# A change to a kernel

A Trainium2 kernel in raw Bass. Each change is traced through the code before it is run; then its result is given, and at the end why.

## The inputs

From the reference program:

~~~python
kernel_name = 'mk_lm_tower_d1_tok_ids256_r4_776bfb'
~~~

The reference program's inputs, by name, type and shape:

~~~text
x: int32 [2, 2048]
L0_tok_token_W: float32 [128, 64]
L0_tok_pe: float32 [128, 64]
L0_attn_ln1_g: float32 [64]
L0_attn_ln1_b: float32 [64]
L0_attn_qkv_w: float32 [64, 192]
L0_attn_qkv_b: float32 [192]
L0_attn_bias_table: float32 [1023]
L0_attn_scale: float32 []
L0_attn_proj_w: float32 [64, 64]
L0_attn_proj_b: float32 [64]
L0_attn_ln2_g: float32 [64]
L0_attn_ln2_b: float32 [64]
L0_ffn_Wg: float32 [64, 8]
L0_ffn_bg: float32 [8]
L0_ffn_bias: float32 [8]
L0_ffn_W1: float32 [8, 64, 128]
L0_ffn_b1: float32 [8, 128]
L0_ffn_W2: float32 [8, 128, 64]
L0_ffn_b2: float32 [8, 64]
~~~

## The kernel

This version passes the check below. Parts that the changes do not touch are left out, as marked.

~~~python
from contextlib import ExitStack
import concourse.bass as bass
from concourse import mybir
F32 = mybir.dt.float32
F16 = mybir.dt.float16
BF16 = mybir.dt.bfloat16
I32 = mybir.dt.int32
U32 = mybir.dt.uint32
ALU = mybir.AluOpType
ACT = mybir.ActivationFunctionType
AX = mybir.AxisListType
P = 128
VOCAB = 128
D = 64
SEQS, LEN = 2, 2048
ROWS = LEN // P
TABLE = 1023
FIRST = LEN // 2
SEP_ID, PAD_ID = 13, 1
SKIP_ID = 128
EXPERTS, HID = 8, 128
EPS = 1e-5
ABSENT = -1e30
ESCALE = 32768.0
XSCALE = 64.0
HSCALE = 32.0
YSCALE = HSCALE * XSCALE
TOE = 1408
TOE_FLAT = TOE - 1024
NQ = 4
HALF = NQ * P
JBLK = FIRST // P
GROUPS, SIX = 3, 6
BLOCKS = GROUPS * SIX
TRIO = 3
TRIOS = BLOCKS // TRIO
BY_POOL = 3
HSLOTS = 4
S0, S1, SK = 0, 128, 257
GW = 386
IDS = 257
W1W = EXPERTS * HID + EXPERTS
C_G2, C_B2, C_PB, C_GB, C_SC = 3 * D, 4 * D, 5 * D, 6 * D, 6 * D + 2 * EXPERTS
VECS = C_SC + 1
C_PROJ, C_G1, C_B1 = 3 * D, 4 * D, 4 * D + 1
QW = 4 * D + 2
def build(nc, x, token_w, vecs, qkv, bias_table, w1g, w2b1, b2, out):
    ids_dram = nc.dram_tensor("ids_scratch", (SEQS, LEN), BF16, kind="Internal").ap()
    with ExitStack() as ctx:
        def sb(name, shape, dt=F32):
            return ctx.enter_context(nc.sbuf_tensor(name, shape, dt))
        def sem(name):
            return ctx.enter_context(nc.semaphore(name))
        bank = [ctx.enter_context(nc.psum_tensor(f"bank{i}", [P, 512], F32)) for i in range(8)]
# ... lines 55 to 130 left out
        a_sb = sb("a_sb", [P, 2, HALF])
# ... lines 132 to 135 left out
        h_all = sb("h_all", [P, BLOCKS, D])
        fin_all = sb("fin_all", [P, BLOCKS, D])
# ... lines 138 to 147 left out
        var2 = sb("var2", [P, SIX])
# ... lines 149 to 162 left out
        comb = sb("comb", [P, 2, SIX, EXPERTS])
# ... lines 164 to 166 left out
        prod = sb("prod", [P, 2, EXPERTS, D])
        acc = sb("acc", [P, TRIO, D])
        fin_part = sb("fin_part", [P, 3, 3, D], BF16)
# ... lines 170 to 175 left out
        s_dve = sem("s_dve")
# ... lines 177 to 214 left out
        s_m = sem("s_m")
        s_a = sem("s_a")
        s_asb = sem("s_asb")
        s_p = sem("s_p")
        s_sk = sem("s_sk")
        s_skp = sem("s_skp")
        s_skT = sem("s_skT")
        s_skTsb = sem("s_skTsb")
        s_u = sem("s_u")
        s_usq = sem("s_usq")
# ... lines 225 to 227 left out
        s_var2 = sem("s_var2")
        s_rs2 = sem("s_rs2")
# ... lines 230 to 237 left out
        s_hid = sem("s_hid")
        s_lo_d = sem("s_lo_d")
        s_lo_p = sem("s_lo_p")
        s_w2s = sem("s_w2s")
        s_y = sem("s_y")
        s_prod = sem("s_prod")
        s_fin = sem("s_fin")
        s_fpart = sem("s_fpart")
        s_look = sem("s_look")
        s_looked = sem("s_looked")
        s_out = sem("s_out")
        def bcast(ap, shape, axis):
            return ap.unsqueeze(axis).to_broadcast(shape)
        def tile_s(t):
            return 1 - t // 2, t % 2
        LO_DVE = (3, 5)
        LO_POOL = tuple(e for e in range(EXPERTS) if e not in LO_DVE)
        def wait_lo(eng, n):
            k, e = n // EXPERTS, n % EXPERTS
            if e in LO_DVE:
                eng.wait_ge(s_lo_d, len(LO_DVE) * k + LO_DVE.index(e) + 1)
            else:
                eng.wait_ge(s_lo_p, len(LO_POOL) * k + LO_POOL.index(e) + 1)
        def low_part(eng, k, e):
            n = EXPERTS * k + e
            eng.wait_ge(s_hid, n + 1)
            if k >= 2:
                eng.wait_ge(s_y, TRIO * (k - 1))
            return eng.tensor_tensor(hid_lo[:, k % 2, e, :], hid[:, n % HSLOTS, :], hid_hi[:, k % 2, e, :], ALU.subtract)
        M_BANK = [7, 0, 2, 1]
        A_BANK = [5, 6]
        Y_BANK = [6, 7]
        bank5h = bank[5].bitcast(F16)
        LOGITS = bank[5][:, 448:448 + SIX * EXPERTS]
        class Chain:
            def __init__(self, eng, s):
                self.eng, self.s, self.n = eng, s, 0
            def link(self, ins):
                self.n += 1
                ins.then_inc(self.s, 1)
                self.eng.wait_ge(self.s, self.n)
        block = ctx.enter_context(nc.Block())
        @block.sync
        def _(sp):
            sp.dma_start(ids_i[:], x.rearrange("s (r p) -> r s p", p=P)).then_inc(loads["ids"], 16)
            sp.dma_start(vec[:], vecs.partition_broadcast(P)).then_inc(loads["vecs"], 16)
            sp.dma_start(table_all[:], bias_table[0:TABLE].partition_broadcast(P)).then_inc(loads["table"], 16)
            sp.wait_ge(s_ids, 1)
            sp.dma_start(ids_dram.rearrange("s (r p) -> r s p", p=P), ids_b[:]).then_inc(loads["scratch"], 16)
            sp.dma_start(hankel[:], bass.AP(bias_table.tensor, 0, [[1, P], [1, 1024]])).then_inc(loads["hankel"], 16)
            sp.wait_ge(loads["scratch"], 16)
            sp.dma_start(ids_all[:, 0:SEQS * LEN],
                         ids_dram.rearrange("s n -> (s n)").partition_broadcast(P)).then_inc(loads["ids_all"], 16)
            sp.dma_start(w1_sb[:], w1g).then_inc(loads["w1"], 16)
            sp.dma_start(b2_row[:], b2).then_inc(loads["b2"], 16)
            sp.dma_start(w2_sb[:], w2b1).then_inc(loads["w2"], 16)
            sp.wait_ge(s_b2p, 1)
            sp.dma_start(b2_k[:], b2_part[:]).then_inc(loads["b2_k"], 16)
            stores = 0
            def store(dst, src):
                sp.dma_start(dst, src).then_inc(s_out, 16)
            def rows_of(s, b, n):
                r0 = FIRST + P * (b - (2 if s else 10))
                return out[s, r0:r0 + P * n, :].rearrange("(b p) d -> p b d", p=P)
            for k in range(TRIOS):
                sp.wait_ge(s_fin, k + 1)
                b = TRIO * k
                if k == 0:
                    store(out[1, FIRST + 1:FIRST + P, :], fin_all[1:P, 2, :])
                elif b < 10 < b + TRIO:
                    store(rows_of(1, b, 10 - b), fin_all[:, b:10, :])
                    store(rows_of(0, 10, b + TRIO - 10), fin_all[:, 10:b + TRIO, :])
                    stores += 1
                else:
                    store(rows_of(int(b < 10), b, TRIO), fin_all[:, b:b + TRIO, :])
                stores += 1
                if k == 4:
                    for s in range(SEQS):
                        sp.wait_ge(s_looked, s + 1)
                        store(out[s, 0:FIRST, :].rearrange("(n p) d -> p n d", p=P), looked[:, s, :, :])
                    sp.wait_ge(s_looked, 3)
                    store(out[1, FIRST:FIRST + 1, :], looked1[:])
                    stores += 3
            sp.wait_ge(s_out, 16 * stores)
        @block.gpsimd
        def _(pool):
# ... lines 324 to 339 left out
            for c in range(BY_POOL):
                pool.tensor_scalar(oneh_j[:, c, :], iota_h[:], id_col[:, c:c + 1], 0.0, ALU.is_equal, ALU.add).then_inc(s_onejp, 1)
            def parts(src, dst, left):
                link(pool.tensor_copy(dst(0), src))
                link(pool.tensor_tensor(left, src, dst(0), ALU.subtract))
                link(pool.tensor_copy(dst(1), left))
                link(pool.tensor_tensor(left, left, dst(1), ALU.subtract))
                return pool.tensor_copy(dst(2), left)
            rest3 = rest[:].rearrange("p (s d) -> p s d", d=D)
            pool.wait_ge(s_hv, 1)
            link(pool.tensor_tensor(hb[:], hv, bcast(vec[:, C_B2:C_B2 + D], [P, 3, D], 1), ALU.add))
            parts(hb[:], lambda i: h_part[:, i], rest3).then_inc(s_hb, 1)
            pool.wait_ge(loads["w1"], 16)
            link(pool.tensor_scalar(w1_sb[:], w1_sb[:], XSCALE, 0.0, ALU.mult, ALU.add))
            link(pool.tensor_copy(w1_hi[:], w1_sb[:]))
            pool.tensor_tensor(w1_lo[:], w1_sb[:], w1_hi[:], ALU.subtract).then_inc(s_w1s, 1)
            pool.wait_ge(s_vp, 2)
            pool.wait_ge(s_absent, 1)
            for s in range(SEQS):
                pool.tensor_scalar(vh[:, s, :], vp[:, s, :], cnt_half[:, s, 2:3], 0.0, ALU.mult, ALU.add)
            link(pool.tensor_scalar(vh_skip[:], vp[0:1, 2, :], sk_half[0:1, 2:3], 0.0, ALU.mult, ALU.add))
            pool.tensor_tensor(v_sel[:], ident[0:NQ, 0:NQ].unsqueeze(2).to_broadcast([NQ, NQ, D + 1]),
                               bcast(vp[0:NQ, 2, :], [NQ, NQ, D + 1], 1), ALU.mult).then_inc(s_vh, 1)
            pool.wait_ge(loads["w2"], 16)
            pool.tensor_scalar(b1_col[:], w2_sb[:, EXPERTS * D:], HSCALE, 0.0, ALU.mult, ALU.add)
            w2 = w2_sb[:, 0:EXPERTS * D]
            link(pool.tensor_scalar(w2, w2, XSCALE, 0.0, ALU.mult, ALU.add))
            link(pool.tensor_copy(w2_hi[:], w2))
            pool.tensor_tensor(w2_lo[:], w2, w2_hi[:], ALU.subtract).then_inc(s_w2s, 1)
            def rsqrt1(g):
                pool.wait_ge(s_var1, g + 1)
                pool.tensor_tensor(rs1[:], var1[:], neghalf[:, 0:SIX], ALU.pow).then_inc(s_rs1, 1)
            def rsqrt2(g):
                pool.wait_ge(s_var2, g + 1)
                pool.tensor_tensor(rs2[:], var2[:], neghalf[:, 0:SIX], ALU.pow).then_inc(s_rs2, 1)
            rsqrt1(0)
            rsqrt2(0)
            for k in range(TRIOS):
                for e in LO_POOL:
                    low_part(pool, k, e).then_inc(s_lo_p, 1)
                    if (k, e) in ((0, 4), (2, 4)):
                        rsqrt1(k // 2 + 1)
                    if (k, e) in ((1, 0), (3, 0)):
                        rsqrt2(k // 2 + 1)
                if k == 2:
                    pool.wait_ge(s_fin, 1)
                    parts(fin_all[:, 0:3, :], lambda i: fin_part[:, i], rest3).then_inc(s_fpart, 1)
        @block.scalar
        def _(act):
            act.dma_start(w_tok[:], token_w).then_inc(loads["w_tok"], 16)
            act.dma_start(qkv_sb[:], qkv).then_inc(loads["qkv"], 16)
            act.preload_act_table(ACT.Exp)
            act.wait_ge(s_hT, 1)
            act.wait_ge(loads["qkv"], 16)
            act.activation(hvT[0:D, :], bank[2][0:D, 0:IDS], ACT.Identity, bias=qkv_sb[0:D, C_B1:C_B1 + 1],
                           scale=qkv_sb[0:D, C_G1:C_G1 + 1]).then_inc(s_hTsb, 1)
# ... lines 396 to 398 left out
            act.wait_ge(s_qkv, 1)
            act.copy(qT[:], bank[3][0:D, 0:IDS]).then_inc(s_qsb, 1)
            for s in range(SEQS):
                act.wait_ge(s_onet, s + 1)
                act.activation(oneh_junk[:, FIRST * s:FIRST * (s + 1) + s], oneh_t[:, LEN * s + FIRST:LEN * (s + 1) + s],
                               ACT.Copy, accum_out=cnt_late[:, s:s + 1]).then_inc(s_cntlate, 1)
            act.wait_ge(s_qkv, 3)
            act.copy(vT[:], bank[5][0:D, 0:IDS]).then_inc(s_qsb, 1)
            act.wait_ge(s_gmax, 1)
            for n, (a, b) in enumerate(((S0, S1), (S1, SK), (SK, GW))):
                act.activation(eg[:, a:b], bank[6][:, a:b], ACT.Exp, bias=gmax[:, n:n + 1]).then_inc(s_eg, 1)
            act.wait_ge(s_egT, 1)
            act.copy(egT[:, 0:2, :], bank[3][:, 0:2 * P].rearrange("p (s d) -> p s d", d=P))
            act.copy(egT[0:1, 2, :], bank[3][0:1, 2 * P:3 * P]).then_inc(s_egTsb, 1)
            def squares(g):
                act.wait_ge(s_u, g + 1)
                if g >= 1:
                    act.wait_ge(s_var1, g)
                act.activation(usq[:], bank[3][:, 0:SIX * (D + 1)].rearrange("p (b d) -> p b d", d=D + 1)[:, :, 0:D],
                               ACT.Square).then_inc(s_usq, 1)
            for t in range(4):
                act.wait_ge(s_a, t + 1)
                if t >= 2:
                    act.wait_ge(s_p, t - 1)
                act.copy(a_sb[:, t % 2, :], bank[A_BANK[t % 2]][:, :]).then_inc(s_asb, 1)
                if t == 0:
                    squares(0)
            act.wait_ge(s_w2s, 1)
            for k in range(TRIOS):
                g = k // 2
                if k % 2 == 0:
                    act.wait_ge(s_xT, g + 1)
                    act.copy(xT[:, g % 2, :], bank5h[:, 0:SIX * P]).then_inc(s_xTsb, 1)
                for e in range(EXPERTS):
                    n = EXPERTS * k + e
                    act.wait_ge(s_z, n + 1)
                    if n >= HSLOTS:
                        wait_lo(act, n - HSLOTS)
                    if k >= 2:
                        act.wait_ge(s_y, TRIO * (k - 1))
                    for dst in (hid[:, n % HSLOTS, :], hid_hi[:, k % 2, e, :]):
                        ins = act.activation(dst, bank[n % 3][:, 0:TRIO * P], ACT.Relu, bias=b1_col[:, e:e + 1],
                                             scale=HSCALE / (XSCALE * XSCALE))
                    ins.then_inc(s_hid, 1)
                    if k % 2 == 0 and e == 0:
                        act.wait_ge(s_gd, g + 1)
                        act.activation(ge[:], gd[:], ACT.Exp).then_inc(s_ge, 1)
                    if k in (0, 2) and e == 3:
                        squares(g + 1)
                    if k == 5 and e in (4, 6, 7):
                        n = (4, 6, 7).index(e)
                        act.wait_ge(s_look, n + 1)
                        if n < 2:
                            act.copy(looked[:, n, :, :], bank[5][:, :].rearrange("p (n d) -> p n d", d=D)).then_inc(s_looked, 1)
                        else:
                            act.copy(looked1[:], bank[5][0:1, 0:D]).then_inc(s_looked, 1)
        @block.vector
        def _(dve):
            ch = Chain(dve, s_dve)
# ... lines 458 to 477 left out
            dve.wait_ge(s_hv, 1)
            def row_stats(src, stats, means, var, n, mul, add, signal):
                for i in range(n):
                    ins = dve.bn_stats(stats[:, i, :], src[:, i, :])
                link(ins)
                for i in range(n):
                    ins = dve.bn_aggr(means[:, i, :], stats[:, i, :])
                link(ins)
                dve.tensor_scalar(var[:], means[:, :, 1], mul, add, ALU.mult, ALU.add).then_inc(signal, 1)
            def centre(dst, src, means, n):
                return dve.tensor_tensor(dst, src, means[:, :, 0].unsqueeze(2).to_broadcast([P, n, D]), ALU.subtract)
            def rescale(dst, src, rs, n):
                return dve.tensor_tensor(dst, src, rs[:].unsqueeze(2).to_broadcast([P, n, D]), ALU.mult)
            row_stats(hv, vstat, vmv, vvar, 3, 1.0, EPS, s_vvar)
# ... lines 492 to 514 left out
            def one_hot_cols(a, b):
                return dve.tensor_scalar(oneh_t[:, a:b], ids_all[:, a:b], iota_p[:, 0:1], None, ALU.is_equal)
# ... lines 517 to 522 left out
            dve.tensor_copy(toe_hi[:, 0:TOE_FLAT], toe_hi[:, TOE_FLAT:TOE_FLAT + 1].to_broadcast([P, TOE_FLAT]))
            dve.tensor_copy(toe_lo[:, 0:TOE_FLAT], toe_lo[:, TOE_FLAT:TOE_FLAT + 1].to_broadcast([P, TOE_FLAT])).then_inc(s_toe, 1)
            dve.wait_ge(s_qkv, 2)
            dve.tensor_copy(kT[:], bank[4][0:D, 0:IDS]).then_inc(s_ksb, 1)
# ... lines 527 to 556 left out
            dve.wait_ge(s_vp, 1)
            link(dve.tensor_reduce(vsum[:], vp[:, :, 0:D], AX.X, ALU.add))
            link(dve.tensor_scalar(vmean[:], vsum[:], 1.0 / D, None, ALU.mult))
            dve.tensor_tensor(vp[:, :, 0:D], vp[:, :, 0:D], vmean[:].unsqueeze(2).to_broadcast([P, 3, D]),
                              ALU.subtract).then_inc(s_vp, 1)
            dve.wait_ge(s_eg, 3)
            link(dve.tensor_scalar(eg_hi[:], eg[:], ESCALE, None, ALU.mult))
            dve.scalar_tensor_tensor(eg_lo[:], eg[:], ESCALE, eg_hi[:], ALU.mult, ALU.subtract).then_inc(s_egs, 1)
            dve.wait_ge(loads["b2"], 16)
            link(dve.tensor_scalar(b2_row[:], b2_row[:], YSCALE, None, ALU.mult))
            link(dve.tensor_copy(b2_part[:, 0], b2_row[:]))
            link(dve.tensor_tensor(b2_rest[:], b2_row[:], b2_part[:, 0], ALU.subtract))
            link(dve.tensor_copy(b2_part[:, 1], b2_rest[:]))
            link(dve.tensor_tensor(b2_rest[:], b2_rest[:], b2_part[:, 1], ALU.subtract))
            dve.tensor_copy(b2_part[:, 2], b2_rest[:]).then_inc(s_b2p, 1)
            def key_part(t):
                s, half = tile_s(t)
                dve.wait_ge(s_m, t + 1)
                dve.wait_ge(s_asb, t + 1)
                dve.scalar_tensor_tensor(pT[:, t, :], bank[M_BANK[t]][:, :], flat_w[:, s, half:half + 1],
                                         a_sb[:, t % 2, :], ALU.add, ALU.mult).then_inc(s_p, 1)
            U = bank[3][:, 0:SIX * (D + 1)].rearrange("p (b d) -> p b d", d=D + 1)
            H = bank[4][:, 0:SIX * D].rearrange("p (b d) -> p b d", d=D)
            def rows_a(g):
                dve.wait_ge(s_usq, g + 1)
                link(dve.tensor_copy(dens[:], U[:, :, D]))
                dve.scalar_tensor_tensor(deps[:], dens[:], EPS, dens[:], ALU.mult, ALU.mult)
                link(dve.tensor_reduce(uss[:], usq[:], AX.X, ALU.add))
                dve.scalar_tensor_tensor(var1[:], uss[:], 1.0 / D, deps[:], ALU.mult, ALU.add).then_inc(s_var1, 1)
            def rows_b(g):
                hg = h_all[:, SIX * g:SIX * (g + 1), :]
                dve.wait_ge(s_rs1, g + 1)
                link(rescale(on[:], U[:, :, 0:D], rs1, SIX))
                link(dve.tensor_tensor(og[:], on[:], bcast(vec[:, C_G2:C_G2 + D], [P, SIX, D], 1), ALU.mult))
                dve.tensor_tensor(hg, og[:], H, ALU.add).then_inc(s_h2, 1)
                dve.wait_ge(s_h2, g + 1)
                row_stats(hg, stat, mv, var2, SIX, 1.0 / (XSCALE * XSCALE), EPS / (XSCALE * XSCALE), s_var2)
                link(centre(xc[:], hg, mv, SIX))
            def rows_c(g):
                dve.wait_ge(s_rs2, g + 1)
                link(rescale(xn[:], xc[:], rs2, SIX))
                if g >= 2:
                    dve.wait_ge(s_xT, g - 1)
                link(dve.tensor_copy(xs[:, g % 2, :, 0, :], xn[:]))
                dve.tensor_tensor(xs[:, g % 2, :, 1, :], xn[:], xs[:, g % 2, :, 0, :], ALU.subtract).then_inc(s_xs, 1)
            def choose_a(g):
                dve.wait_ge(s_lg, g + 1)
                dve.scalar_tensor_tensor(lg[:], LOGITS.rearrange("p (b e) -> p b e", e=EXPERTS),
                                         1.0 / (XSCALE * XSCALE), bcast(gb_sum[:, :], [P, SIX, EXPERTS], 1),
                                         ALU.mult, ALU.add).then_inc(s_lgread, 1)
                dve.wait_ge(s_lgread, g + 1)
                for i in range(SIX):
                    ins = dve.max(top[:, i, :], lg[:, i, :])
                link(ins)
                dve.tensor_tensor(gd[:], top[:, :, 1], top[:, :, 0], ALU.subtract).then_inc(s_gd, 1)
                for i in range(SIX):
                    ins = dve.max_index(tix[:, i, :], top[:, i, :], lg[:, i, :])
                link(ins)
                dve.tensor_copy(tixf[:], tix[:, :, 0:2].rearrange("p b j -> p j b"))
            def choose_b(g):
                dve.wait_ge(s_ge, g + 1)
                link(dve.tensor_scalar(gs[:], ge[:], 1.0, YSCALE, ALU.add, ALU.mult))
                link(dve.reciprocal(gw[:, 0, :], gs[:]))
                dve.tensor_tensor(gw[:, 1, :], gw[:, 0, :], ge[:], ALU.mult)
                four = [P, 2, SIX, EXPERTS]
                link(dve.tensor_tensor(sel[:], iota_row[:, 0:EXPERTS].unsqueeze(1).unsqueeze(1).to_broadcast(four),
                                       tixf[:].unsqueeze(3).to_broadcast(four), ALU.is_equal))
                link(dve.tensor_tensor(sel[:], sel[:], gw[:].unsqueeze(3).to_broadcast(four), ALU.mult))
                link(dve.tensor_tensor(comb[:, g % 2], sel[:, 0], sel[:, 1], ALU.add))
            def combine(n):
                i, b = n % TRIO, n % SIX
                dve.wait_ge(s_y, n + 1)
                dve.tensor_tensor(prod[:, n % 2], bank[Y_BANK[n % 2]][:, :].rearrange("p (e d) -> p e d", d=D),
                                  comb[:, n // SIX % 2, b, :].unsqueeze(2).to_broadcast([P, EXPERTS, D]), ALU.mult).then_inc(s_prod, 1)
                dve.wait_ge(s_prod, n + 1)
                link(dve.tensor_reduce(acc[:, i, :], prod[:, n % 2].rearrange("p e d -> p d e"), AX.X, ALU.add))
                if i == TRIO - 1:
                    bs = slice(n - TRIO + 1, n + 1)
                    dve.tensor_tensor(fin_all[:, bs, :], acc[:], h_all[:, bs, :], ALU.add).then_inc(s_fin, 1)
            def skip_key(half):
                dve.wait_ge(s_sk, half + 1)
                q = slice(NQ * half, NQ * half + NQ)
                link(dve.tensor_copy(sk_a[:, q], bank[1][:, 8 + NQ * half:8 + NQ * (half + 1)]))
                dve.scalar_tensor_tensor(sk_p[:, q], bank[1][:, q], sk_flat[:, half:half + 1], sk_a[:, q],
                                         ALU.add, ALU.mult).then_inc(s_skp, 1)
            def skip_key_rows(half):
                dve.wait_ge(s_skT, half + 1)
                dve.tensor_copy(sk_pT[:, half, :], bank[1][0:NQ, 0:P]).then_inc(s_skTsb, 1)
            skip_key(0)
            key_part(0)
            skip_key_rows(0)
            for s in range(SEQS):
                one_hot_cols(LEN * s, LEN * s + FIRST)
            link(dve.tensor_tensor(gb_sum[:], vec[:, C_GB:C_GB + EXPERTS], vec[:, C_GB + EXPERTS:C_SC], ALU.add))
            rows_a(0)
            skip_key(1)
            rows_b(0)
            key_part(1)
            skip_key_rows(1)
            rows_c(0)
            key_part(2)
            key_part(3)
            def low(k, e):
                low_part(dve, k, e).then_inc(s_lo_d, 1)
            choose_a(0)
            choose_b(0)
            low(0, 3)
            rows_a(1)
            low(0, 5)
            rows_b(1)
            for k in range(TRIOS):
                if k in (1, 3):
                    choose_a((k + 1) // 2)
                combine(TRIO * k)
                if k + 1 < TRIOS:
                    low(k + 1, 3)
                if k in (0, 2):
                    rows_c(k // 2 + 1)
                if k == 1:
                    rows_a(2)
                combine(TRIO * k + 1)
                if k + 1 < TRIOS:
                    low(k + 1, 5)
                if k in (1, 3):
                    choose_b((k + 1) // 2)
                combine(TRIO * k + 2)
                if k == 1:
                    rows_b(2)
        @block.tensor
        def _(pe_):
            mm = pe_.matmul
            pe_.wait_ge(s_ident, 1)
            pe_.wait_ge(s_ids, 1)
            for s in range(SEQS):
                ins = pe_.transpose(bank[0].bitcast(BF16)[:, ROWS * s:ROWS * s + ROWS], ids_b[:, s, :],
                                    ident_b[0:ROWS, 0:ROWS])
            ins.then_inc(s_idT, 1)
            pe_.wait_ge(s_hl, 1)
# ... lines 695 to 704 left out
            for s in range(SEQS):
                for c in range(2):
                    for j in range(NQ):
                        mm(bank[1][:, 2 * s + c:2 * s + c + 1], oneh_j[:, JBLK * s + NQ * c + j, :], ones_h[:],
                           start=(j == 0), stop=(j == NQ - 1))
            mm(bank[1][:, 8:8 + ROWS], ones_b[:], skip_j[:], start=True, stop=True).then_inc(s_cnt, 1)
            def of_slot(x, i):
                return x[:, P * i:P * i + P] if i < 2 else x[:, 2 * P:IDS].to_broadcast([D, P])
            pe_.wait_ge(s_qsb, 2)
            for i in range(3):
                ins = mm(bank[2][:, D * i:D * i + D], of_slot(vT, i), qkv_sb[0:D, C_PROJ:C_PROJ + D], start=True, stop=True)
            ins.then_inc(s_vproj, 1)
            def weights(t):
                s, half = tile_s(t)
                if t == 1:
                    pe_.wait_ge(s_idcol, 1)
                if t == 3:
                    pe_.wait_ge(s_skTsb, 2)
                js = (NQ, 2 * NQ)[half]
                for j in range(js):
                    z = TOE_FLAT + HALF * half - P * j
                    for part, toe in enumerate((toe_hi, toe_lo)):
                        ins = mm(bank[M_BANK[t]][:, :], oneh_j[:, JBLK * s + j, :], toe[:, z:z + HALF],
                                 start=(j == 0 and part == 0), stop=(j == js - 1 and part == 1))
                ins.then_inc(s_m, 1)
            def scores(t):
                s, half = tile_s(t)
                if t == 0:
                    pe_.wait_ge(s_qsb, 2)
                if t >= 2:
                    pe_.wait_ge(s_asb, t - 1)
                q0 = LEN * s + FIRST + HALF * half
                dst = bank[A_BANK[t % 2]][:, :]
                mm(dst, eg_hi[:, P * s:P * s + P], oneh_t[:, q0:q0 + HALF], start=True, stop=False)
                ins = mm(dst, eg_lo[:, P * s:P * s + P], oneh_t[:, q0:q0 + HALF], start=False, stop=(s == 0))
                if s:
                    for part, e in enumerate((eg_hi, eg_lo)):
                        ins = mm(dst, e[0:1, SK:SK + P], skip_row[:, q0 - LEN:q0 - LEN + HALF], start=False, stop=part == 1)
                ins.then_inc(s_a, 1)
            def skip_weights(half):
                for i in range(NQ * half, NQ * half + NQ):
                    js = NQ * (half + 1)
                    for j in range(js):
                        z = TOE_FLAT + P * (i - j)
                        for part, toe in enumerate((toe_hi, toe_lo)):
                            mm(bank[1][:, i:i + 1], toe[:, z:z + P], skip_j[:, j:j + 1],
                               start=(j == 0 and part == 0), stop=(j == js - 1 and part == 1))
            def skip_scores(half):
                for i in range(NQ * half, NQ * half + NQ):
                    q0 = FIRST + P * i
                    for part, e in enumerate((eg_hi, eg_lo)):
                        mm(bank[1][:, 8 + i:9 + i], oneh_t[:, LEN + q0:LEN + q0 + P], e[:, SK - 1:SK],
                           start=part == 0, stop=False)
                    for part, e in enumerate((eg_hi, eg_lo)):
                        ins = mm(bank[1][:, 8 + i:9 + i], skip_row[:, q0:q0 + P], e[0:1, GW - 1:GW],
                                 start=False, stop=part == 1)
                ins.then_inc(s_sk, 1)
            def skip_turn(half):
                pe_.wait_ge(s_skp, half + 1)
                pe_.transpose(bank[1][0:NQ, 0:P], sk_p[:, NQ * half:NQ * half + NQ], ident[:]).then_inc(s_skT, 1)
            def embedded(b, i):
                h = bank[4][:, D * i:D * (i + 1)]
# ... lines 767 to 778 left out
            def attended(b, i):
# ... lines 780 to 788 left out
                t = 2 * (1 - s) + half
                pe_.wait_ge(s_p, t + 1)
                ins = mm(u, pT[:, t, P * r:P * r + P], vp[:, s, :], start=True, stop=(s == 0))
                if s:
                    pe_.wait_ge(s_skTsb, half + 1)
                    ins = mm(u, sk_pT[:, half, :], v_sel[:, r, :], start=False, stop=True)
                return ins
# ... lines 796 to 803 left out
            ins.then_inc(s_g, 1)
            weights(0)
            pe_.wait_ge(s_eg, 3)
            for s in range(SEQS):
# ... lines 808 to 811 left out
            skip_scores(0)
            scores(0)
            def results(g):
                if g >= 1:
                    pe_.wait_ge(s_h2, g)
                for i in range(SIX):
                    embedded(SIX * g + i, i)
                if g == 0:
                    skip_turn(0)
                for i in range(SIX):
                    ins = attended(SIX * g + i, i)
                ins.then_inc(s_u, 1)
            def turn(g):
                pe_.wait_ge(s_xs, g + 1)
                if g == 0:
                    pe_.wait_ge(s_asb, 3)
                else:
                    pe_.wait_ge(s_lgread, g)
                for b in range(SIX):
                    ins = pe_.transpose(bank5h[:, P * b:P * b + P], xs[:, g % 2, b, :, :].rearrange("p a d -> p (a d)"),
                                        ident_h[:])
                ins.then_inc(s_xT, 1)
            def gate(g):
                pe_.wait_ge(s_xTsb, g + 1)
                for b in range(SIX):
                    for part, w in enumerate((w1_hi, w1_lo)):
                        ins = mm(LOGITS[:, EXPERTS * b:EXPERTS * (b + 1)], xT[:, g % 2, P * b:P * b + P],
                                 w[:, EXPERTS * HID:W1W], start=part == 0, stop=part == 1)
                ins.then_inc(s_lg, 1)
            def first_layer(k, e):
                n = EXPERTS * k + e
                if n >= 3:
                    pe_.wait_ge(s_hid, n - 2)
                for part, w in enumerate((w1_hi, w1_lo)):
                    ins = mm(bank[n % 3][:, 0:TRIO * P], w[:, HID * e:HID * (e + 1)],
                             xT[:, k // 2 % 2, TRIO * P * (k % 2):TRIO * P * (k % 2 + 1)], start=part == 0, stop=part == 1)
                ins.then_inc(s_z, 1)
            def second_layer(n):
                k, i = n // TRIO, n % TRIO
                y = bank[Y_BANK[n % 2]]
                pe_.wait_ge(s_hid, EXPERTS * (k + 1))
                if n >= 2:
                    pe_.wait_ge(s_prod, n - 1)
                mm(y[:, :], ones_b[0:3, :], b2_k[:], start=True, stop=True)
                for e in range(EXPERTS):
                    for w in (w2_hi, w2_lo):
                        mm(y[:, D * e:D * e + D], hid_hi[:, k % 2, e, P * i:P * i + P], w[:, D * e:D * e + D],
                           start=False, stop=False, skip_group_check=True)
                if i == 0:
                    wait_lo(pe_, EXPERTS * k + LO_DVE[-1])
                    wait_lo(pe_, EXPERTS * k + LO_POOL[-1])
                for e in range(EXPERTS):
                    ins = mm(y[:, D * e:D * e + D], hid_lo[:, k % 2, e, P * i:P * i + P], w2_hi[:, D * e:D * e + D],
                             start=False, stop=True, skip_group_check=True)
                ins.then_inc(s_y, 1)
            def look(dst, s, col, n, q):
                for part in range(3):
                    ins = mm(dst, oneh_t[:, col:col + n], fin_part[:, part, 1 - s, :], start=part == 0,
                             stop=(s == 0 and part == 2))
                if s:
                    for part in range(3):
                        ins = mm(dst, skip_row[:, q:q + n], fin_part[0:1, part, 2, :], start=False, stop=part == 2)
                return ins
            def look_up(n):
                if n == 0:
                    pe_.wait_ge(s_fpart, 1)
                    pe_.wait_ge(s_lgread, 3)
                else:
                    pe_.wait_ge(s_looked, n)
                if n < 2:
                    for i in range(FIRST // P):
                        ins = look(bank[5][:, D * i:D * i + D], n, LEN * n + P * i, P, P * i)
                else:
                    ins = look(bank[5][0:1, 0:D], 1, SEQS * LEN, 1, LEN)
                ins.then_inc(s_look, 1)
            pe_.wait_ge(s_hb, 1)
            pe_.wait_ge(s_vh, 1)
            pe_.wait_ge(s_egTsb, 1)
            results(0)
            skip_weights(1)
            skip_scores(1)
            weights(1)
            scores(1)
            skip_turn(1)
            weights(2)
            scores(2)
            weights(3)
            scores(3)
            pe_.wait_ge(s_w1s, 1)
            turn(0)
            pe_.wait_ge(s_xTsb, 1)
            pe_.wait_ge(s_w2s, 1)
            pe_.wait_ge(s_p, 4)
            first_layer(0, 0)
            gate(0)
            for e in range(1, EXPERTS):
                first_layer(0, e)
                if e == 3:
                    results(1)
            pe_.wait_ge(s_asb, 4)
            pe_.wait_ge(loads["b2_k"], 16)
            for k in range(TRIOS):
                if k + 1 < TRIOS:
                    if (k + 1) % 2 == 0:
                        turn((k + 1) // 2)
                        pe_.wait_ge(s_xTsb, (k + 1) // 2 + 1)
                    for e in range(NQ):
                        first_layer(k + 1, e)
                        if e == 1 and (k + 1) % 2 == 0:
                            gate((k + 1) // 2)
                for i in range(TRIO):
                    second_layer(TRIO * k + i)
                    if k + 1 < TRIOS:
                        for e in range(*((4, 6), (6, 8), (8, 8))[i]):
                            first_layer(k + 1, e)
                        if k == 1 and i == 0:
                            results(2)
                        if k == 4:
                            look_up(i)
def kernel(**inputs):
    import numpy as _np
    import concourse.bacc as _bacc
    from concourse import mybir as _mybir
    from concourse.bass_utils import run_bass_kernel_spmd as _run
    a = {n.removeprefix("L0_"): _np.asarray(v) for n, v in inputs.items()}
    table = a["attn_bias_table"]
    w1 = a["ffn_W1"].transpose(1, 0, 2).reshape(D, -1)
    w1 = _np.concatenate([w1, a["ffn_Wg"]], 1)
    proj = _np.concatenate([a["attn_proj_w"], a["attn_ln1_g"][:, None], a["attn_ln1_b"][:, None]], 1)
    proj = _np.concatenate([proj, proj[:1]], 0)
    packed = {
        "x": a["x"],
        "token_w": a["tok_token_W"],
        "vecs": _np.concatenate([a["tok_pe"][0], a["tok_pe"][1], a["tok_token_W"][PAD_ID], a["attn_ln2_g"],
                                 a["attn_ln2_b"], a["attn_proj_b"], a["ffn_bg"], a["ffn_bias"],
                                 a["attn_scale"].reshape(1)]),
        "qkv": _np.concatenate([_np.concatenate([a["attn_qkv_w"], a["attn_qkv_b"][None]], 0), proj], 1),
        "bias_table": _np.concatenate([table, _np.repeat(table[-1:], 1151 - TABLE)]),
        "w1g": _np.concatenate([w1, w1], 0),
        "w2b1": _np.concatenate([a["ffn_W2"].transpose(1, 0, 2).reshape(HID, -1), a["ffn_b1"].T], 1),
        "b2": a["ffn_b2"].reshape(1, -1),
    }
    nc = _bacc.Bacc("TRN2", target_bir_lowering=False, num_devices=1)
    arrays, args = {}, []
    for name, v in packed.items():
        v = _np.ascontiguousarray(v)
        arrays[f"in_{name}_dram"] = v
        args.append(nc.dram_tensor(f"in_{name}_dram", v.shape, _mybir.dt.from_np(v.dtype), kind="ExternalInput").ap())
    args.append(nc.dram_tensor("out_0_dram", (SEQS, LEN, D), F32, kind="ExternalOutput").ap())
    build(nc, *args)
    r = _run(nc, [arrays], core_ids=[0])
    return r.results[0]["out_0_dram"]
~~~

## The check

Each version is built for the chip and then run in the instruction-level simulator with its race detector on. The run must end, and the outputs must be finite and agree with the reference within bounds. A version can fail by a data race, a semaphore race, a deadlock, NaN or inf, wrong values, a read of memory that it has not written, or a refusal by the build. The simulator fills memory that was never written with NaN and refuses most reads of bytes that still belong to an earlier tile. The race detector takes semaphore waits and drains, with what follows from them, as order. Queue order serves between TensorE's matmuls and transposes, except in the row-tile case below; on another engine it does not order a compute instruction's write after an earlier compute instruction's read, whatever the distance. It also counts as data races, when nothing orders them, two engines on one PSUM bank and 32-partition quadrant, reads included; two matmuls from different row tiles of one tiling mode into one bank and quadrant; and two Pool instructions in which different Q7 cores both read or both write the same 16 partitions, the cores being counted from each operand's start partition. A wait on an engine's compute instruction covers its earlier compute instructions. Most reads of SBUF or PSUM bytes last written under another tensor's name are refused, padding included.

## Change 1, to the kernel above

~~~diff
--- before.py
+++ after.py
@@ -35,7 +35,7 @@
 TRIO = 3
 TRIOS = BLOCKS // TRIO
 BY_POOL = 3
-HSLOTS = 4
+HSLOTS = 6
 S0, S1, SK = 0, 128, 257
 GW = 386
 IDS = 257
@@ -250,22 +250,20 @@
             return ap.unsqueeze(axis).to_broadcast(shape)
         def tile_s(t):
             return 1 - t // 2, t % 2
-        LO_DVE = (3, 5)
-        LO_POOL = tuple(e for e in range(EXPERTS) if e not in LO_DVE)
+        LO_DVE = ((3, 5), (), (), (5,), (5,), (5,))
+        LO_POOL = tuple(tuple(e for e in range(EXPERTS) if e not in on_dve) for on_dve in LO_DVE)
         def wait_lo(eng, n):
             k, e = n // EXPERTS, n % EXPERTS
-            if e in LO_DVE:
-                eng.wait_ge(s_lo_d, len(LO_DVE) * k + LO_DVE.index(e) + 1)
-            else:
-                eng.wait_ge(s_lo_p, len(LO_POOL) * k + LO_POOL.index(e) + 1)
+            s, by = (s_lo_d, LO_DVE) if e in LO_DVE[k] else (s_lo_p, LO_POOL)
+            eng.wait_ge(s, sum(len(by[i]) for i in range(k)) + by[k].index(e) + 1)
         def low_part(eng, k, e):
             n = EXPERTS * k + e
             eng.wait_ge(s_hid, n + 1)
             if k >= 2:
                 eng.wait_ge(s_y, TRIO * (k - 1))
             return eng.tensor_tensor(hid_lo[:, k % 2, e, :], hid[:, n % HSLOTS, :], hid_hi[:, k % 2, e, :], ALU.subtract)
-        M_BANK = [7, 0, 2, 1]
-        A_BANK = [5, 6]
+        M_BANK = [7, 0, 2, 7]
+        A_BANK = [5, 6, 7, 6]
         Y_BANK = [6, 7]
         bank5h = bank[5].bitcast(F16)
         LOGITS = bank[5][:, 448:448 + SIX * EXPERTS]
@@ -372,18 +370,30 @@
             def rsqrt2(g):
                 pool.wait_ge(s_var2, g + 1)
                 pool.tensor_tensor(rs2[:], var2[:], neghalf[:, 0:SIX], ALU.pow).then_inc(s_rs2, 1)
+            def fin_parts(step):
+                src = fin_all[:, 0:3, :]
+                if step == 0:
+                    pool.wait_ge(s_fin, 1)
+                    link(pool.tensor_copy(fin_part[:, 0], src))
+                elif step == 1:
+                    link(pool.tensor_tensor(rest3, src, fin_part[:, 0], ALU.subtract))
+                elif step == 2:
+                    link(pool.tensor_copy(fin_part[:, 1], rest3))
+                elif step == 3:
+                    link(pool.tensor_tensor(rest3, rest3, fin_part[:, 1], ALU.subtract))
+                else:
+                    pool.tensor_copy(fin_part[:, 2], rest3).then_inc(s_fpart, 1)
             rsqrt1(0)
             rsqrt2(0)
             for k in range(TRIOS):
-                for e in LO_POOL:
+                for e in LO_POOL[k]:
                     low_part(pool, k, e).then_inc(s_lo_p, 1)
                     if (k, e) in ((0, 4), (2, 4)):
                         rsqrt1(k // 2 + 1)
-                    if (k, e) in ((1, 0), (3, 0)):
-                        rsqrt2(k // 2 + 1)
-                if k == 2:
-                    pool.wait_ge(s_fin, 1)
-                    parts(fin_all[:, 0:3, :], lambda i: fin_part[:, i], rest3).then_inc(s_fpart, 1)
+                    if (k, e) in ((1, 0), (2, 7)):
+                        rsqrt2(k)
+                    if k == 3 and e < 5:
+                        fin_parts(e)
         @block.scalar
         def _(act):
             act.dma_start(w_tok[:], token_w).then_inc(loads["w_tok"], 16)
@@ -416,19 +426,22 @@
                     act.wait_ge(s_var1, g)
                 act.activation(usq[:], bank[3][:, 0:SIX * (D + 1)].rearrange("p (b d) -> p b d", d=D + 1)[:, :, 0:D],
                                ACT.Square).then_inc(s_usq, 1)
-            for t in range(4):
+            def score_tile(t):
                 act.wait_ge(s_a, t + 1)
                 if t >= 2:
                     act.wait_ge(s_p, t - 1)
-                act.copy(a_sb[:, t % 2, :], bank[A_BANK[t % 2]][:, :]).then_inc(s_asb, 1)
-                if t == 0:
-                    squares(0)
+                act.copy(a_sb[:, t % 2, :], bank[A_BANK[t]][:, :]).then_inc(s_asb, 1)
+            score_tile(0)
+            squares(0)
+            score_tile(1)
             act.wait_ge(s_w2s, 1)
             for k in range(TRIOS):
                 g = k // 2
                 if k % 2 == 0:
                     act.wait_ge(s_xT, g + 1)
                     act.copy(xT[:, g % 2, :], bank5h[:, 0:SIX * P]).then_inc(s_xTsb, 1)
+                if k == 0:
+                    score_tile(2)
                 for e in range(EXPERTS):
                     n = EXPERTS * k + e
                     act.wait_ge(s_z, n + 1)
@@ -445,6 +458,8 @@
                         act.activation(ge[:], gd[:], ACT.Exp).then_inc(s_ge, 1)
                     if k in (0, 2) and e == 3:
                         squares(g + 1)
+                    if k == 0 and e == 7:
+                        score_tile(3)
                     if k == 5 and e in (4, 6, 7):
                         n = (4, 6, 7).index(e)
                         act.wait_ge(s_look, n + 1)
@@ -589,6 +604,8 @@
                 link(rescale(on[:], U[:, :, 0:D], rs1, SIX))
                 link(dve.tensor_tensor(og[:], on[:], bcast(vec[:, C_G2:C_G2 + D], [P, SIX, D], 1), ALU.mult))
                 dve.tensor_tensor(hg, og[:], H, ALU.add).then_inc(s_h2, 1)
+            def rows_b2(g):
+                hg = h_all[:, SIX * g:SIX * (g + 1), :]
                 dve.wait_ge(s_h2, g + 1)
                 row_stats(hg, stat, mv, var2, SIX, 1.0 / (XSCALE * XSCALE), EPS / (XSCALE * XSCALE), s_var2)
                 link(centre(xc[:], hg, mv, SIX))
@@ -623,14 +640,15 @@
                                        tixf[:].unsqueeze(3).to_broadcast(four), ALU.is_equal))
                 link(dve.tensor_tensor(sel[:], sel[:], gw[:].unsqueeze(3).to_broadcast(four), ALU.mult))
                 link(dve.tensor_tensor(comb[:, g % 2], sel[:, 0], sel[:, 1], ALU.add))
-            def combine(n):
-                i, b = n % TRIO, n % SIX
+            def weigh(n):
                 dve.wait_ge(s_y, n + 1)
                 dve.tensor_tensor(prod[:, n % 2], bank[Y_BANK[n % 2]][:, :].rearrange("p (e d) -> p e d", d=D),
-                                  comb[:, n // SIX % 2, b, :].unsqueeze(2).to_broadcast([P, EXPERTS, D]), ALU.mult).then_inc(s_prod, 1)
+                                  comb[:, n // SIX % 2, n % SIX, :].unsqueeze(2).to_broadcast([P, EXPERTS, D]),
+                                  ALU.mult).then_inc(s_prod, 1)
+            def gather(n):
                 dve.wait_ge(s_prod, n + 1)
-                link(dve.tensor_reduce(acc[:, i, :], prod[:, n % 2].rearrange("p e d -> p d e"), AX.X, ALU.add))
-                if i == TRIO - 1:
+                link(dve.tensor_reduce(acc[:, n % TRIO, :], prod[:, n % 2].rearrange("p e d -> p d e"), AX.X, ALU.add))
+                if n % TRIO == TRIO - 1:
                     bs = slice(n - TRIO + 1, n + 1)
                     dve.tensor_tensor(fin_all[:, bs, :], acc[:], h_all[:, bs, :], ALU.add).then_inc(s_fin, 1)
             def skip_key(half):
@@ -651,11 +669,11 @@
             rows_a(0)
             skip_key(1)
             rows_b(0)
+            rows_b2(0)
+            rows_c(0)
             key_part(1)
             skip_key_rows(1)
-            rows_c(0)
             key_part(2)
-            key_part(3)
             def low(k, e):
                 low_part(dve, k, e).then_inc(s_lo_d, 1)
             choose_a(0)
@@ -664,24 +682,36 @@
             rows_a(1)
             low(0, 5)
             rows_b(1)
+            rows_b2(1)
+            key_part(3)
             for k in range(TRIOS):
+                n, lows = TRIO * k, LO_DVE[k + 1] if k + 1 < TRIOS else ()
                 if k in (1, 3):
                     choose_a((k + 1) // 2)
-                combine(TRIO * k)
-                if k + 1 < TRIOS:
+                weigh(n)
+                if 3 in lows:
                     low(k + 1, 3)
-                if k in (0, 2):
-                    rows_c(k // 2 + 1)
+                gather(n)
+                if k == 0:
+                    rows_c(1)
                 if k == 1:
                     rows_a(2)
-                combine(TRIO * k + 1)
-                if k + 1 < TRIOS:
+                if k == 2:
+                    rows_c(2)
+                weigh(n + 1)
+                if 5 in lows:
                     low(k + 1, 5)
-                if k in (1, 3):
-                    choose_b((k + 1) // 2)
-                combine(TRIO * k + 2)
+                gather(n + 1)
                 if k == 1:
                     rows_b(2)
+                if k == 3:
+                    choose_b(2)
+                weigh(n + 2)
+                if k == 1:
+                    rows_b2(2)
+                gather(n + 2)
+                if k == 1:
+                    choose_b(1)
         @block.tensor
         def _(pe_):
             mm = pe_.matmul
@@ -714,27 +744,30 @@
             for i in range(3):
                 ins = mm(bank[2][:, D * i:D * i + D], of_slot(vT, i), qkv_sb[0:D, C_PROJ:C_PROJ + D], start=True, stop=True)
             ins.then_inc(s_vproj, 1)
-            def weights(t):
+            def weights(t, j0=0, j1=2 * NQ):
                 s, half = tile_s(t)
                 if t == 1:
                     pe_.wait_ge(s_idcol, 1)
-                if t == 3:
-                    pe_.wait_ge(s_skTsb, 2)
+                if t == 3 and j0 == 0:
+                    pe_.wait_ge(s_asb, 3)
                 js = (NQ, 2 * NQ)[half]
-                for j in range(js):
+                for j in range(j0, min(j1, js)):
                     z = TOE_FLAT + HALF * half - P * j
                     for part, toe in enumerate((toe_hi, toe_lo)):
                         ins = mm(bank[M_BANK[t]][:, :], oneh_j[:, JBLK * s + j, :], toe[:, z:z + HALF],
                                  start=(j == 0 and part == 0), stop=(j == js - 1 and part == 1))
-                ins.then_inc(s_m, 1)
+                if j1 >= js:
+                    ins.then_inc(s_m, 1)
             def scores(t):
                 s, half = tile_s(t)
                 if t == 0:
                     pe_.wait_ge(s_qsb, 2)
-                if t >= 2:
-                    pe_.wait_ge(s_asb, t - 1)
+                if t == 2:
+                    pe_.wait_ge(s_p, 1)
+                if t == 3:
+                    pe_.wait_ge(s_asb, 2)
                 q0 = LEN * s + FIRST + HALF * half
-                dst = bank[A_BANK[t % 2]][:, :]
+                dst = bank[A_BANK[t]][:, :]
                 mm(dst, eg_hi[:, P * s:P * s + P], oneh_t[:, q0:q0 + HALF], start=True, stop=False)
                 ins = mm(dst, eg_lo[:, P * s:P * s + P], oneh_t[:, q0:q0 + HALF], start=False, stop=(s == 0))
                 if s:
@@ -824,7 +857,7 @@
             def turn(g):
                 pe_.wait_ge(s_xs, g + 1)
                 if g == 0:
-                    pe_.wait_ge(s_asb, 3)
+                    pe_.wait_ge(s_asb, 1)
                 else:
                     pe_.wait_ge(s_lgread, g)
                 for b in range(SIX):
@@ -850,7 +883,11 @@
                 k, i = n // TRIO, n % TRIO
                 y = bank[Y_BANK[n % 2]]
                 pe_.wait_ge(s_hid, EXPERTS * (k + 1))
-                if n >= 2:
+                if n == 0:
+                    pe_.wait_ge(s_asb, 4)
+                elif n == 1:
+                    pe_.wait_ge(s_p, 4)
+                else:
                     pe_.wait_ge(s_prod, n - 1)
                 mm(y[:, :], ones_b[0:3, :], b2_k[:], start=True, stop=True)
                 for e in range(EXPERTS):
@@ -858,8 +895,9 @@
                         mm(y[:, D * e:D * e + D], hid_hi[:, k % 2, e, P * i:P * i + P], w[:, D * e:D * e + D],
                            start=False, stop=False, skip_group_check=True)
                 if i == 0:
-                    wait_lo(pe_, EXPERTS * k + LO_DVE[-1])
-                    wait_lo(pe_, EXPERTS * k + LO_POOL[-1])
+                    if LO_DVE[k]:
+                        wait_lo(pe_, EXPERTS * k + LO_DVE[k][-1])
+                    wait_lo(pe_, EXPERTS * k + LO_POOL[k][-1])
                 for e in range(EXPERTS):
                     ins = mm(y[:, D * e:D * e + D], hid_lo[:, k % 2, e, P * i:P * i + P], w2_hi[:, D * e:D * e + D],
                              start=False, stop=True, skip_group_check=True)
@@ -894,21 +932,24 @@
             scores(1)
             skip_turn(1)
             weights(2)
+            turn(0)
             scores(2)
-            weights(3)
-            scores(3)
             pe_.wait_ge(s_w1s, 1)
-            turn(0)
             pe_.wait_ge(s_xTsb, 1)
             pe_.wait_ge(s_w2s, 1)
-            pe_.wait_ge(s_p, 4)
+            pe_.wait_ge(s_p, 2)
             first_layer(0, 0)
             gate(0)
+            pe_.wait_ge(s_skTsb, 2)
             for e in range(1, EXPERTS):
+                if e == 2:
+                    pe_.wait_ge(s_p, 3)
                 first_layer(0, e)
                 if e == 3:
                     results(1)
-            pe_.wait_ge(s_asb, 4)
+                if e >= 4:
+                    weights(3, 2 * (e - 4), 2 * (e - 3))
+            scores(3)
             pe_.wait_ge(loads["b2_k"], 16)
             for k in range(TRIOS):
                 if k + 1 < TRIOS:
@@ -919,13 +960,13 @@
                         first_layer(k + 1, e)
                         if e == 1 and (k + 1) % 2 == 0:
                             gate((k + 1) // 2)
+                    if k == 1:
+                        results(2)
                 for i in range(TRIO):
                     second_layer(TRIO * k + i)
                     if k + 1 < TRIOS:
                         for e in range(*((4, 6), (6, 8), (8, 8))[i]):
                             first_layer(k + 1, e)
-                        if k == 1 and i == 0:
-                            results(2)
                         if k == 4:
                             look_up(i)
 def kernel(**inputs):
~~~

### Trace

1. The hunks in order.
   - `HSLOTS` 4→6: `hid` slots.
   - `LO_DVE`/`LO_POOL` become per-trio lists: counts of `s_lo_d`, `s_lo_p`.
   - `M_BANK[3]` 1→7; `A_BANK` is 5, 6, 7, 6.
   - Pool: `fin_parts` steps spread over k=3; `rsqrt2(2)` moves to (2,7).
   - Act: `score_tile(2)` follows the first `xT` copy; `score_tile(3)` follows hid n=7.
   - DVE: `rows_b` split into `rows_b`/`rows_b2`; `combine` into `weigh`/`gather`; `key_part(3)`, `choose_b`, `rows_c` moved.
   - PE: `weights(3)` in four chunks, waits of `scores`, `turn`, `second_layer` changed, `results(2)` earlier.

2. Does `hid` grow safely? If it is sized by `HSLOTS` (its line is left out), two more slots of 384 fp32 add 3072 bytes per partition; no total can be formed. Act writes slot n%6 after `wait_lo(act, n - HSLOTS)`: n=6 waits for (0,0), n=29 for (2,7), n=47 for (5,1). The reader of the old slot is exactly that subtraction.

3. Do the counts match the increments? Pool lists have 6, 8, 8, 7, 7, 7 members. (2,7) waits for 6+8+7+1 = 22, and Pool's 22nd low part is (2,7). DVE emits (0,3), (0,5), then at k=2, 3, 4 `low(k + 1, 5)`. (3,5) waits for 2+0+0+1 = 3, the third increment. For k=1 `if LO_DVE[k]:` skips the empty list. Each semaphore has one incrementing engine.

4. Can a buffer half change engine without order? `hid_lo[0,5]` is written by DVE at k=0 and by Pool at k=2. Pool's `s_y >= 3` follows `second_layer(2)` on PE, which follows the waits in `second_layer(0)` for (0,5) and (0,7). That covers the write, PE's read, and the earlier Pool parts. The same chain orders Act's new `hid_hi` write after the old low-part reads.

5. Bank 7, use by use. `weights(0)` is read by `key_part(0)` (`s_p` 1). `scores(2)` has `if t == 2: pe_.wait_ge(s_p, 1)`, then Act copies it (`s_asb` 3). `weights(3,0,2)` waits `s_asb >= 3`; `key_part(3)` reads it (`s_p` 4); `second_layer(1)` waits `s_p >= 4`. No two engines meet here; the Trainium skill warns that guarding must be by bank and quadrant, and each wait covers the whole bank.

6. Bank 6: `scores(1)` → `s_asb` 2 → `scores(3)` → `s_asb` 4 → `second_layer(0)`, whose `n == 0` branch waits for 4. Bank 5: `scores(0)` is copied at `s_asb` 1, then `turn(0)` writes after that wait; `scores(2)` no longer uses it. `gate(0)` follows `s_xTsb` 1.

7. Banks 0, 1, 2 now receive `first_layer` before all key parts are done. Bank 0 is guarded by `s_p >= 2` (`key_part(1)`), bank 1 by `s_skTsb >= 2`, bank 2 by `if e == 2: pe_.wait_ge(s_p, 3)`. All three precede the respective write.

8. Does chunking damage the sum in bank 7? Calls are (0,2), (2,4), (4,6), (6,8). `start` is true only for j=0, part 0, and `stop` only for j=7, part 1; `if j1 >= js` increments `s_m` once, to 4. Intervening `first_layer` matmuls go to banks 0–2, and the Trainium skill confines a first-matmul clear to its own bank, so the partial sum is not cleared. Unchunked calls have j1=8, at least js.

9. `a_sb[0]` is rewritten by `score_tile(2)` after `s_p` 1, `a_sb[1]` by `score_tile(3)` after `s_p` 2; these are the previous readers.

10. Startup cycle? PE passes `weights(2)`, then `turn(0)` needs `s_xs` 1. DVE reaches `rows_c(0)` before `key_part(1)`, needing only `s_rs1`, `s_rs2`, `s_sk` 2. Act finishes `score_tile(1)`, copies `xT`, then awaits `s_a` 3 from `scores(2)`, which follows `turn(0)`. `key_part(1)`, `skip_key_rows(1)`, `key_part(2)` then release `s_p` 3. Act's `s_gd` 1 comes from `choose_a(0)` right after. `turn(0)` also passes ahead of `s_w1s`, but DVE waited for `s_rs2` 1, which Pool posts after its weight splits, so earlier Pool writes stay covered.

11. Trio 0: after hid 4 Act needs `s_u` 2; PE issues `results(1)` after `first_layer(0,3)`, needing `s_h2` 1 and (blocks 10, 11, t=2) `s_p` 3. Act n=6 and 7 need Pool (0,0), (0,1), which precede `rsqrt1(1)`. `rows_a(1)` follows `low(0,3)`, so `s_var1` 2 arrives. `scores(3)` follows `first_layer(0,7)`; `score_tile(3)` follows hid 8; `key_part(3)` follows `low(0,5)`. Nothing waits backwards.

12. Middle trip, k=1: `results(2)` comes after `first_layer(2,3)` and needs `s_h2` 2, `s_p` 4, both posted before the DVE loop. Act's squares(2) after hid 20 gives `rows_a(2)`; Pool (2,4) gives `rs1`; `rows_b(2)`, `weigh(5)`, `rows_b2(2)` give `s_var2` 3. Pool (2,7) signals its low part before `rsqrt2(2)`, so `second_layer(6)` is not held. `weigh(5)` needs y 6, which needs `s_prod` 4 only. `choose_b(1)` has `s_ge` 2 from Act after hid 17.

13. Late trips: `low(3,5)` sits after `weigh(7)`, needing hid 30; `first_layer(3,5)` is issued before `second_layer(7)`. `low(4,5)` needs hid 38 likewise. At k=4 `low(5,5)` needs hid 46; Act first serves look 1 after hid 45, and `look_up(0)` follows `first_layer(5,5)`. `look_up(1)` follows `first_layer(5,7)`, whose `s_hid` 45 is already posted.

14. DVE scratch: is `prod[n%2]` rewritten while read? `gather(n)` links its reduce before `weigh(n+2)`. `acc` read by the final add is rewritten only after the next gather's `s_prod` wait, which covers the add. `comb[1]` is ready at the end of k=1 for n=6; `comb[0]` is rewritten at k=3, after n=5 and before n=12. `h_all` is read in `rows_b2` after its `s_h2` wait.

15. `fin_parts(0..4)`: e=0 to 4 are all in `LO_POOL[3]`. Steps 0–3 are linked, step 4 posts `s_fpart` once; step 0 waits `s_fin` 1. Sources and destinations are the old ones.

16. `attended` is partly left out, but its printed `s_p` and `s_skTsb` waits remain. No fault was found. The riskiest access is `scores(2)`/`weights(3)` on bank 7, closed by `pe_.wait_ge(s_p, 1)` and `pe_.wait_ge(s_asb, 3)`. The residual doubt is the unseen SBUF total. The forecast is a pass.

Verdict before the run: it passes the check (chance of passing: 88 in 100).

### Result

The version passed the check.

## Why change 1 passed

A near version failed with a data race:

~~~text
RaceCondition: Single-core race (core 0)
WRITE(var2) without proper synchronization with prior op READ(var2) which is Pool instruction #57, but this WRITE is only synchronized with Pool instructions through #54.
Prior Instruction I-188 :  PL TensorTensor wait:S[s_var2]>=2 out=[dt.float32@rs2_set:[[6, 128], [1, 6]]] in=[dt.float32@var2_set:[[6, 128], [1, 6]], dt.float32@neghalf_set:[[8, 128], [1, 6]]] op=AluOpType.pow  update:S[s_rs2]++1
[cut]
~~~

From that version to this one (the hunks that bear on the fault; 15 others are left out):

~~~diff
--- before.py
+++ after.py
@@ -373,16 +371,28 @@
                 pool.wait_ge(s_var2, g + 1)
                 pool.tensor_tensor(rs2[:], var2[:], neghalf[:, 0:SIX], ALU.pow).then_inc(s_rs2, 1)
+            def fin_parts(step):
+                src = fin_all[:, 0:3, :]
+                if step == 0:
+                    pool.wait_ge(s_fin, 1)
+                    link(pool.tensor_copy(fin_part[:, 0], src))
+                elif step == 1:
+                    link(pool.tensor_tensor(rest3, src, fin_part[:, 0], ALU.subtract))
+                elif step == 2:
+                    link(pool.tensor_copy(fin_part[:, 1], rest3))
+                elif step == 3:
+                    link(pool.tensor_tensor(rest3, rest3, fin_part[:, 1], ALU.subtract))
+                else:
+                    pool.tensor_copy(fin_part[:, 2], rest3).then_inc(s_fpart, 1)
             rsqrt1(0)
             rsqrt2(0)
             for k in range(TRIOS):
-                for e in LO_POOL:
+                for e in LO_POOL[k]:
                     low_part(pool, k, e).then_inc(s_lo_p, 1)
                     if (k, e) in ((0, 4), (2, 4)):
                         rsqrt1(k // 2 + 1)
                     if (k, e) in ((1, 0), (2, 7)):
-                        rsqrt2((k + 1) // 2)
-                if k == 3:
-                    pool.wait_ge(s_fin, 1)
-                    parts(fin_all[:, 0:3, :], lambda i: fin_part[:, i], rest3).then_inc(s_fpart, 1)
+                        rsqrt2(k)
+                    if k == 3 and e < 5:
+                        fin_parts(e)
         @block.scalar
         def _(act):
~~~

The place that could most easily break is the pairing of Pool's `rsqrt2` calls with DVE's rewriting of `var2`. The line `if (k, e) in ((1, 0), (2, 7)):` calls `rsqrt2(k)`, so the arguments are 1 and 2. `rsqrt2(1)` is followed by DVE's `dve.wait_ge(s_rs2, g + 1)` in `rows_c(1)`, before `rows_b2(2)` writes `var2`. `rsqrt2(2)` waits for `s_var2` 3, which that write posts.

The near version had the same condition but called `rsqrt2((k + 1) // 2)`. At (2, 7) that is `rsqrt2(1)` again: it waits only for `s_var2` 2, already met, and reads `var2` while DVE may be rewriting it for group 2.

The message fits: Pool instruction #57 has `wait:S[s_var2]>=2`, and the write is ordered only through #54. In that version's order `rsqrt1(2)` after (2, 4) is likely #54, awaited in `rows_b(2)`; (2, 6) and (2, 7) follow, then the second `rsqrt2(1)` as #57. The first call was already covered by `rows_c(1)`.

The deciding rule comes from the check and the message: a write needs a wait that covers the earlier read on another engine.

On a chip. No chip run of this version is shown, and a pass in the simulator leaves that open.

The trace in hindsight. The forecast was right. Step 12 came nearest: it placed `rsqrt2(2)` at (2,7) after `s_var2` 3, but no step asked whether the `var2` rewrite follows the read by `rsqrt2(1)`.

Step 10 is false in "needing only `s_rs1`, `s_rs2`, `s_sk` 2": before `rows_c(0)` DVE also waits for `s_usq` 1 in `rows_a(0)`, among others, all posted before `turn(0)` is needed. Step 12 is false in "needs `s_prod` 4 only": `second_layer(5)` also waits for `s_hid` 16.

Step 2 could form no SBUF total and step 16 kept that doubt; the pass settles that it builds. `attended`, partly left out, was used in steps 11, 12 and 16 through its printed waits; the lines that give each block its `s` and `half` there are not printed.

To carry over. When calls that carry a group index move to other loop trips, evaluate the index at each new trip, and check that each group's read of a reused buffer is awaited before the next group's write.
